# A change to a kernel

A Trainium2 kernel in raw Bass. Each change is traced through the code before it is run; then its result is given, and at the end why.

## The inputs

From the reference program:

~~~python
kernel_name = 'mk_adaln_ffn_d4_seqx_r4_2518c5'
~~~

The reference program's inputs, by name, type and shape:

~~~text
x: float32 [4, 512, 512]
fside_BxSxS_0: float32 [4, 512, 512]
cond_512: float32 [4, 128]
L0_cond_w: float32 [512]
L0_cond_u: float32 [512]
L0_ffn_w1: float32 [2048, 512]
L0_ffn_b1: float32 [2048]
L0_ffn_ln_g: float32 [2048]
L0_ffn_ln_b: float32 [2048]
L0_ffn_w2: float32 [512, 2048]
L0_ffn_b2: float32 [512]
L1_cond_w: float32 [512]
L1_cond_u: float32 [512]
L1_ffn_w_up: float32 [1024, 512]
L1_ffn_w_down: float32 [512, 1024]
L2_cond_w: float32 [512]
L2_cond_u: float32 [512]
L2_ffn_W_gate: float32 [8, 512]
L2_ffn_w_gate_proj: float32 [8, 512, 256]
L2_ffn_w_up_proj: float32 [8, 512, 256]
L2_ffn_w_down_proj: float32 [8, 256, 512]
L3_cond_w: float32 [512]
L3_cond_u: float32 [512]
L3_ffn_SU_ug: float32 [512]
L3_ffn_SU_dp: float32 [2048]
L3_ffn_Wscale_ug: float32 [4096]
L3_ffn_Wscale_dp: float32 [512]
L3_ffn_W_up: float32 [2048, 512]
L3_ffn_W_gate: float32 [2048, 512]
L3_ffn_W_down: float32 [512, 2048]
~~~

## The kernel

This version passes the check below. Parts that the changes do not touch are left out, as marked.

~~~python
from contextlib import ExitStack
import concourse.bass as bass
from concourse import mybir
F32 = mybir.dt.float32
F32R = mybir.dt.float32r
BF16 = mybir.dt.bfloat16
U32 = mybir.dt.uint32
ALU = mybir.AluOpType
ACT = mybir.ActivationFunctionType
AXIS = mybir.AxisListType
ds = bass.ds
P = 128
LAYERS = 4
BATCH, TIME, CH = 4, 512, 512
TOK = BATCH * TIME
CT = CH // P
TILES = TOK // P
TPB = TIME // P
UNITS = CT * BATCH
FF0, FF1, FF3 = 2048, 1024, 2048
# ... lines 21 to 29 left out
EXP_LN_TABLES = "natural_log_exp_and_others"
BACK = 3
class Event:
    def __init__(self, sem, step, per=1):
        self.sem, self.step, self.per, self.base = sem, step, per, 0
    def after(self, i):
        return i * (self.step // self.per) + (self.base + self.step)
def pipeline(eng, schedule, n, unroll=2, back=BACK, peel=0):
    schedule = [entry if len(entry) == 3 else entry + (1,) for entry in schedule]
    deepest = max(lag for _, lag, _ in schedule)
    back *= max(every for _, _, every in schedule)
    lead = -(-max(deepest + back, peel) // unroll) * unroll
    bodies = (n - lead) // unroll
    def step(j, base, u, peeled):
        for op, lag, every in schedule:
            if (u - lag) % every or peeled and not 0 <= j - lag < n:
                continue
            if every == 1:
                op(j - lag, (u - lag) % unroll)
            else:
                number = (u - lag) // every
                op(base(every) + number, number % (unroll // every))
    for j in range(lead):
        step(j, lambda every: 0, j, True)
    if bodies > 0:
        with eng.Fori(0, bodies) as r:
            for u in range(unroll):
                step(r * unroll + (lead + u), lambda every: r * (unroll // every) + lead // every, u, False)
    for j in range(lead + max(bodies, 0) * unroll, n + deepest):
        step(j, lambda every: 0, j, True)
class Core:
    def __init__(self, nc, ctx):
        self.nc, self.ctx, self.events, self.retired = nc, ctx, {}, []
# ... lines 63 to 74 left out
    def dma_event(self, name, tiles=1, slots=2):
        return [self.event(f"{name}{s}", 16, slots * tiles) for s in range(slots)]
    def sb(self, scope, name, shape, dtype):
        return scope.enter_context(self.nc.sbuf_tensor(name, shape, dtype))
    def pair(self, scope, name, shape, dtype):
        return [self.sb(scope, f"{name}{s}", shape, dtype) for s in range(2)]
    def banks(self, scope, name, shape, dtype=F32):
        return scope.enter_context(self.nc.psum_tensor(name, shape, dtype))
# ... lines 83 to 86 left out
def wait_dma(eng, slots, i, slot):
    if isinstance(i, int) and i < 0:
        return
    eng.wait_ge(slots[slot].sem, slots[slot].after(i - slot * slots[slot].per // len(slots)))
def up_to_last(i):
    return min(i, TILES - 1) if isinstance(i, int) else i
# ... lines 93 to 165 left out
class DownTransform:
    def __init__(self, core, scope, src, dst, h, bank, name):
        self.core, self.src, self.dst, self.h, self.bank, self.name = core, src, dst, h, bank, name
        pair = lambda n, dt: core.pair(scope, f"{name}_{n}", [P, CH], dt)
        self.a, self.hi, self.lo, self.out = pair("a", F32), pair("hi", F32R), pair("lo", F32R), pair("out", F32)
        self.loaded, self.stored = core.dma_event(f"{name}_loaded"), core.dma_event(f"{name}_stored")
        self.e = {}
    def E(self, name):
        return self.e.setdefault(name, self.core.event(f"{self.name}_{name}"))
    def on(self, eng, stage):
        return lambda i, slot: stage(eng, i, slot % 2)
# ... lines 177 to 205 left out
        advance(self.e.values(), FF3 // P)
        advance(self.loaded + self.stored, FF3 // P // 2)
class Ternary:
    def __init__(self, core, c, name, raw, parts):
        self.c, self.parts, self.raw = c, parts, raw
        self.loaded = core.dma_event(f"{name}_loaded")
        self.rounded, self.signed = core.event(f"{name}_rounded"), core.event(f"{name}_signed")
    def load(self, eng, i):
        wait(eng, self.signed, i - 2)
        done(eng.dma_start(self.raw[i % 2], self.parts[i][0]), self.loaded[i % 2])
    def round(self, eng, i):
        raw, inv = self.raw[i % 2], self.c["wscale_inv"]
        wait_dma(eng, self.loaded, i, i % 2)
        column = self.parts[i][2]
        done(eng.tensor_scalar(raw, raw, inv[:, column:column + 1], ROUND, ALU.mult, ALU.add), self.rounded)
    def sign(self, eng, i):
        wait(eng, self.rounded, i)
        done(eng.activation(self.parts[i][1], self.raw[i % 2], ACT.Sign, bias=self.c["neg_round"][:, :]),
             self.signed)
    def two_per_step(self, eng, stage):
        def op(i, slot):
            if isinstance(i, int) and 2 * i < len(self.parts):
                stage(eng, 2 * i)
# ... lines 229 to 235 stand in the diff
        self.k_in = core.dma_event(f"wkv{slots}_loaded", slots=slots)
        self.sent = core.dma_event(f"wkv{slots}_stored", slots=slots)
        self.e = {}
        buf = lambda n: [core.sb(scope, f"wkv{layer}_{n}{p}", [P, TIME], F32) for p in range(slots)]
        self.k, self.ek, self.eu, self.ekv = buf("k"), buf("ek"), buf("eu"), buf("ekv")
        self.fd, self.bd, self.fn, self.bn = buf("fd"), buf("bd"), buf("fn"), buf("bn")
    def E(self, name):
        return self.e.setdefault(name, self.core.event(f"wkv_{name}"))
    def on(self, eng, stage):
        return lambda i, slot: stage(eng, i, slot % self.slots)
    def load(self, eng, i, p):
        wait(eng, self.E("num"), i - self.slots)
        done(eng.dma_start(self.k[p][:, :], self.fside[:, ds(i * TIME, TIME)]), self.k_in[p])
    def cap(self, eng, i, p):
        wait_dma(eng, self.k_in, i, p)
        wait(eng, self.E("den"), i - self.slots)
        wait(eng, self.E("scan_d"), i - self.slots)
        wait(eng, self.E("extra_v"), i - self.slots)
        eng.tensor_scalar(self.ek[p][:, :], self.k[p][:, :], 30.0, None, ALU.min)
        done(eng.tensor_scalar(self.eu[p][:, :], self.k[p][:, :], self.u[:, ds(i, 1)], 30.0, ALU.add, ALU.min),
             self.E("capped"))
    def exps(self, eng, i, p):
        if self.gate is None:
            eng.preload_act_table_set(EXP_LN_TABLES)
        wait(eng, self.E("capped"), i)
        eng.activation(self.ek[p][:, :], self.ek[p][:, :], ACT.Exp)
        done(eng.activation(self.eu[p][:, :], self.eu[p][:, :], ACT.Exp), self.E("exps"))
    def products(self, eng, i, p):
        wait(eng, self.E("exps"), i)
        wait(eng, self.E("newton"), i - self.slots)
# ... lines 266 to 274 left out
    def scan_d(self, eng, i, p):
        wait(eng, self.E("exps"), i)
        wait(eng, self.E("ratio"), i - self.slots)
        done(self.scans(eng, i, self.ek[p], self.fd[p], self.bd[p]), self.E("scan_d"))
    def scan_n(self, eng, i, p):
        wait(eng, self.E("ekv"), i)
        wait(eng, self.E("num"), i - self.slots)
        wait_dma(eng, self.sent, i - self.slots, p)
        done(self.scans(eng, i, self.ekv[p], self.fn[p], self.bn[p]), self.E("scan_n"))
    def den(self, eng, i, p):
        fd = self.fd[p][:, :]
        wait(eng, self.E("scan_d"), i)
        done(eng.tensor_tensor(fd, fd, self.bd[p][:, :], ALU.add), self.E("both"))
        wait(eng, self.E("both"), i)
        wait(eng, self.E("extra"), i)
        done(eng.tensor_tensor(fd, fd, self.eu[p][:, :], ALU.add), self.E("den"))
        wait(eng, self.E("den"), i)
        done(eng.tensor_scalar(fd, fd, 1e-8, None, ALU.max), self.E("den_max"))
    def num(self, eng, i, p):
        fn = self.fn[p][:, :]
        wait(eng, self.E("scan_n"), i)
        done(eng.tensor_tensor(fn, fn, self.bn[p][:, :], ALU.add), self.E("both_n"))
        wait(eng, self.E("both_n"), i)
        wait(eng, self.E("extra_v"), i)
# ... lines 299 to 304 stand in the diff
        wait(eng, self.E("ln"), i)
        done(eng.activation(r0, r0, ACT.Exp, scale=-1.0), self.E("recip"))
    def divide(self, eng, i, p):
        fn, bd, r0 = self.fn[p][:, :], self.bd[p][:, :], self.ekv[p][:, :]
        wait(eng, self.E("recip"), i)
        wait(eng, self.E("both"), i)
        done(eng.tensor_tensor(bd, self.fd[p][:, :], r0, ALU.mult), self.E("residual"))
        wait(eng, self.E("residual"), i)
        done(eng.scalar_tensor_tensor(bd, bd, 2.0, r0, ALU.subtract, ALU.mult), self.E("newton"))
        wait(eng, self.E("newton"), i)
        wait(eng, self.E("num"), i)
        done(eng.scalar_tensor_tensor(fn, fn, self.neg_gain[:, ds(i, 1)], bd, ALU.mult, ALU.mult), self.E("ratio"))
    def gated(self, eng, i, p):
        fn = self.fn[p][:, :]
        wait(eng, self.E("ratio"), i)
        done(eng.tensor_tensor(fn, self.gate[:, ds(i * TIME, TIME)], fn, ALU.mult), self.E("gated"))
    def store(self, eng, i, p):
        wait(eng, self.E("ratio") if self.gate is None else self.E("gated"), i)
        done(eng.dma_start(self.out[:, ds(i * TIME, TIME)], self.fn[p][:, :]), self.sent[p])
    def stored(self, eng):
        for p in range(self.slots):
            wait_dma(eng, self.sent, UNITS - self.slots + p, p)
    def finish(self):
        advance(self.e.values(), UNITS)
        advance(self.k_in + self.sent, UNITS // self.slots)
def front(core, c, d, z_out, down_mid):
    nc = core.nc
    SLOTS = 4
    W12, WUD = FF0 // 4, FF1 // 4
# ... lines 334 to 337 left out
    with ExitStack() as s:
        gate = core.sb(s, "gate", [P, CT * TOK], F32)
        w = Wkv(core, s, c, d["fside"], z_out, 0, SLOTS, gate)
# ... lines 341 to 348 left out
        tern = Ternary(core, c, "tern1", staging,
                       [(d["w12"][:, 0, k:k + PART], c["w1t"][:, k:k + PART], 0) for k in range(0, CT * FF0, PART)])
        NP = len(tern.parts)
        block = s.enter_context(nc.Block())
        @block.sync
        def _(eng):
# ... lines 355 to 364 left out
            pipeline(eng, [(w.on(eng, w.load), 0), (load_x, 0), (dt.on(eng, dt.load), 0), (load_raw, 0),
                           (dt.on(eng, dt.store), 1), (w.on(eng, w.store), 3)], UNITS, SLOTS, SLOTS)
            for k in range(NP):
                tern.load(eng, k)
# ... lines 369 to 371 left out
        def _(eng):
# ... lines 373 to 379 left out
            pipeline(eng, [(abs_sum, 1), (dt.on(eng, dt.product), 1)], UNITS, SLOTS, SLOTS)
        @block.scalar
        def _(eng):
            def gates(i, slot):
                if isinstance(i, int) and i == 1:
                    wait(eng, x_in, 0)
                    for k in range(CT):
                        done(eng.activation(gate[:, k * TOK:(k + 1) * TOK], c["x"][:, k, :], ACT.Sigmoid), gate_done)
                    eng.preload_act_table_set(EXP_LN_TABLES)
# ... lines 389 to 392 left out
            pipeline(eng, [(absolute, 0), (w.on(eng, w.exps), 0), (dt.on(eng, dt.high), 0), (gates, 0),
                           (dt.on(eng, dt.evacuate), 1), (w.on(eng, w.recip), 1)], UNITS, SLOTS, SLOTS)
            for k in range(NP):
                tern.sign(eng, k)
        @block.gpsimd
        def _(eng):
# ... lines 399 to 401 left out
            pipeline(eng, [(gated, 3), (w.on(eng, w.products), 0), (w.on(eng, w.num), 1)], UNITS, SLOTS, SLOTS)
        @block.vector
        def _(eng):
            pipeline(eng, [(w.on(eng, w.cap), 0), (w.on(eng, w.scan_n), 1), (dt.on(eng, dt.low), 1),
                           (w.on(eng, w.scan_d), 0), (w.on(eng, w.den), 1), (w.on(eng, w.divide), 2)],
# ... lines 407 to 413 left out
            for k, total in ((0, P * CT * FF0), (2, P * CT * FF1)):
# ... lines 415 to 419 left out
            for k in range(NP):
                tern.round(eng, k)
    w.finish()
    dt.finish()
def layer0(core, c, d, z_in, w, tern):
# ... lines 425 to 428 left out
    FT = FF0 // P
    PEEL = len(tern.parts) // 2
# ... lines 431 to 433 left out
    with ExitStack() as s:
# ... lines 435 to 437 left out
        a, n, qt2 = pair("a", FF0), pair("n", FF0), pair("qt2_", FF0, BF16)
        y = pair("y", CH)
        junk = core.sb(s, "l0_junk", [P, FF0], BF16)
        ss1, m1, rr1, mr1, iv1, c1, dq1 = (col(x) for x in ("ss1", "m1", "rr1", "mr1", "iv1", "c1", "dq1"))
        mean, ss2, rstd, ss3, m3 = (col(x) for x in ("mean", "ss2", "rstd", "ss3", "m3"))
        rr3, mr3, iv3, c3, dq3 = (col(x) for x in ("rr3", "mr3", "iv3", "c3", "dq3"))
        rows = {k: core.sb(s, f"l0_row_{k}", [P, w], F32) for k, w in (("b1", FF0), ("g", FF0), ("b", FF0), ("b2", CH))}
        p_z = core.banks(s, "l0_pz", [P, CH])
        p_t = core.banks(s, "l0_pt", [P, CH])
        p_a = core.banks(s, "l0_pa", [P, FF0])
# ... lines 448 to 454 left out
        def _(eng):
            for k in rows:
                done(eng.dma_start(rows[k][:, :], d[f"l0_{k}"].to_broadcast([P, rows[k].shape[1]])), rows_in)
            def load(i, p):
                wait(eng, E("rows_of_z"), i - 2)
                done(eng.dma_start(t3(z[p][:, :]), z_in.rearrange("p (k t) -> p k t", k=CT)[:, :, ds(i * P, P)]),
                     z_loaded[p])
            pipeline(eng, [(tern.two_per_step(eng, tern.load), 0), (load, 0), (w.on(eng, w.load), 0),
                           (w.on(eng, w.store), 1)], TILES, peel=PEEL)
            w.stored(eng)
        @block.tensor
        def _(eng):
            def rows_of_z(i, p):
# ... lines 468 to 473 left out
                done(last, E("rows_of_z"))
            def cols_of_q1(i, p):
# ... lines 476 to 479 left out
                done(last, E("cols_of_q1"))
            def up(i, p):
# ... lines 482 to 485 left out
                for m in range(FF0 // 512):
                    for k in range(CT):
                        last = eng.matmul(p_a[:, m * 512:(m + 1) * 512], qt1[p][:, k * P:(k + 1) * P],
                                          w1[:, k * FF0 + m * 512:k * FF0 + (m + 1) * 512],
                                          start=(k == 0), stop=(k == CT - 1))
                done(last, E("up"))
            def cols_of_q2(i, p):
                wait(eng, E("qm2"), i)
                wait(eng, E("a"), up_to_last(i + 2))
                for k in range(FT):
                    last = eng.transpose(p_a[:, k * P:(k + 1) * P], n[p][:, k * P:(k + 1) * P], c["ident"][:, :])
                done(last, E("cols_of_q2"))
            def down(i, p):
                wait(eng, E("qt2a"), i)
                wait(eng, E("qt2b"), i)
                wait(eng, E("y"), i - 1)
                wait(eng, tern.signed, W2_PARTS - 1)
                for k in range(FT):
                    last = eng.matmul(p_y[:, :], qt2[p][:, k * P:(k + 1) * P], w2[:, k * CH:(k + 1) * CH],
                                      start=(k == 0), stop=(k == FT - 1))
                done(last, E("down"))
            def cols_of_y(i, p):
                wait(eng, E("y"), i)
                wait(eng, E("x"), i - 1)
# ... lines 510 to 516 stand in the diff
                wait(eng, E("rows_of_z"), i)
                wait(eng, E("rr1_v"), i - 2)
                wait(eng, E("ss2"), i - 1)
                done(eng.activation(junk[:, 0:CH], p_z[:, :], ACT.Square, accum_out=ss1[p][:, :]), E("ss1"))
            def q1_cols(i, p):
                wait(eng, E("cols_of_q1"), i)
                wait(eng, E("up"), i - 2)
                done(eng.activation(qt1[p][:, :], p_t[:, :], ACT.Identity, bias=c["neg_round"][:, :]), E("qt1"))
            def silu(i, p):
                wait(eng, E("a"), i)
                done(eng.activation(a[p][:, :], a[p][:, :], ACT.Silu), E("silu"))
            def gelu(i, p):
                wait(eng, E("silu"), i)
                wait(eng, E("mean"), i - 2)
                done(eng.activation(a[p][:, :], a[p][:, :], ACT.Gelu, accum_out=mean[p][:, :]), E("gelu"))
            def squares2(i, p):
                wait(eng, E("mean"), i)
                wait(eng, E("rstd_v"), i - 2)
                wait(eng, E("ss3"), i - 2)
                wait(eng, E("ss1"), i)
                done(eng.activation(junk[:, :], a[p][:, :], ACT.Square, bias=mean[p][:, :], accum_out=ss2[p][:, :]),
                     E("ss2"))
            def squares3(i, p):
                wait(eng, E("n"), i)
                wait(eng, E("rr3_v"), i - 2)
                wait(eng, E("ss1"), up_to_last(i + 2))
                wait(eng, E("ss2"), up_to_last(i + 1))
                done(eng.activation(junk[:, :], n[p][:, :], ACT.Square, accum_out=ss3[p][:, :]), E("ss3"))
            def q2_cols(i, p):
                wait(eng, E("cols_of_q2"), i)
# ... lines 547 to 554 stand in the diff
                wait(eng, E(name + "_v"), i)
                done(eng.tensor_tensor(out[p][:, :], out[p][:, :], c["minus_half"][:, :], ALU.pow), E(name))
            def rsqrt1(i, p):
                rsqrt(rr1, p, i, "rr1")
            def rsqrt2(i, p):
                rsqrt(rstd, p, i, "rstd")
            def rsqrt3(i, p):
                rsqrt(rr3, p, i, "rr3")
# ... lines 563 to 573 stand in the diff
                wait(eng, E(ready), i)
                wait(eng, E(last_use), i - 2)
                done(eng.tensor_scalar(out[p][:, :], ss[p][:, :], 1.0 / width, EPS, ALU.mult, ALU.add), E(name + "_v"))
            def scales(i, p, m, rr, mr, iv, cc, dq, wscale, tag):
                wait(eng, E("rr" + tag), i)
                wait(eng, E("m" + tag), i)
                done(eng.tensor_tensor(mr[p][:, :], m[p][:, :], rr[p][:, :], ALU.mult), E("mr" + tag))
                wait(eng, E("mr" + tag), i)
                done(eng.tensor_scalar(mr[p][:, :], mr[p][:, :], EPS, 1.0 / 127.0, ALU.max, ALU.mult), E("mc" + tag))
                wait(eng, E("mc" + tag), i)
                done(eng.reciprocal(iv[p][:, :], mr[p][:, :]), E("iv" + tag))
                wait(eng, E("dq_used" + tag), i - 2)
                done(eng.tensor_tensor(dq[p][:, :], mr[p][:, :], wscale, ALU.mult), E("dq" + tag))
                wait(eng, E("iv" + tag), i)
                done(eng.tensor_tensor(cc[p][:, :], iv[p][:, :], rr[p][:, :], ALU.mult), E("c" + tag))
            e["dq_used1"], e["dq_used3"] = E("a"), E("y")
            def max1(i, p):
                wait(eng, E("rows_of_z"), i)
                wait(eng, E("mr1"), i - 2)
                wait(eng, E("ss1"), i)
                done(eng.tensor_reduce(m1[p][:, :], p_z[:, :], AXIS.X, ALU.max, apply_absolute_value=True), E("m1"))
                mean_square(rr1, ss1, CH, i, p, "ss1", "rr1", "c1")
            def quant1(i, p):
                scales(i, p, m1, rr1, mr1, iv1, c1, dq1, c["wscales"][:, 0:1], "1")
                wait(eng, E("c1"), i)
                wait(eng, E("cols_of_q1"), i - 2)
                done(eng.tensor_scalar(qm1[p][:, :], p_z[:, :], c1[p][:, :], ROUND, ALU.mult, ALU.add), E("qm1"))
            def biased(i, p):
                wait(eng, E("up"), i)
                wait(eng, E("dq1"), i)
                wait(eng, E("t"), i - 2)
                done(eng.scalar_tensor_tensor(a[p][:, :], p_a[:, :], dq1[p][:, :], rows["b1"][:, :], ALU.mult, ALU.add),
                     E("a"))
            def negative_mean(i, p):
                wait(eng, E("gelu"), i)
                done(eng.tensor_scalar(mean[p][:, :], mean[p][:, :], -1.0 / FF0, None, ALU.mult), E("mean"))
            def deviation(i, p):
                mean_square(rstd, ss2, FF0, i, p, "ss2", "rstd", "t")
            def centred(i, p):
                wait(eng, E("rstd"), i)
                wait(eng, E("cols_of_q2"), i - 2)
                done(eng.tensor_scalar(n[p][:, :], a[p][:, :], mean[p][:, :], rstd[p][:, :], ALU.add, ALU.mult), E("t"))
            def max3(i, p):
# ... lines 617 to 624 stand in the diff
                done(eng.tensor_scalar(n[p][:, :], n[p][:, :], c3[p][:, :], ROUND, ALU.mult, ALU.add), E("qm2"))
            def q2_cols(i, p):
                wait(eng, E("cols_of_q2"), i)
                wait(eng, E("down"), i - 2)
                done(eng.tensor_scalar(qt2[p][:, FF0 // 2:], p_a[:, FF0 // 2:], -ROUND, None, ALU.add), E("qt2b"))
            def y_out(i, p):
                wait(eng, E("down"), i)
                wait(eng, E("cols_of_y"), i - 2)
                done(eng.scalar_tensor_tensor(y[p][:, :], p_y[:, :], dq3[p][:, :], rows["b2"][:, :], ALU.mult, ALU.add),
                     E("y"))
            def residual(i, p):
# ... lines 636 to 645 stand in the diff
def layer1(core, c, d, ratio, w, down_mid, down_full):
    nc = core.nc
    e = {}
    def E(name):
        return e.setdefault(name, core.event(f"row_{name}"))
    OT = FF1 // P
    r_in = core.dma_event("row_ratio")
    with ExitStack() as s:
        pair = lambda n, w, dt=F32: core.pair(s, f"l1_{n}_", [P, w], dt)
        col = lambda n: core.pair(s, f"l1_{n}_", [P, 1], F32)
        rt, gate, z, zh, zl = pair("rt", CH), pair("gate", CH), pair("z", CH), pair("zh", CH, F32R), pair("zl", CH, F32R)
        qm1, qt1 = pair("qm1_", CH), pair("qt1_", CH, BF16)
        relu, h, hh, hl = pair("relu", FF1), pair("h", FF1), pair("hh", FF1, F32R), pair("hl", FF1, F32R)
        qm2, qt2, y = pair("qm2_", FF1), pair("qt2_", FF1, BF16), pair("y", CH)
        m1, iv1, c1, dq1, ds1 = (col(x) for x in ("m1", "iv1", "c1", "dq1", "ds1"))
        m2, iv2, c2, dq2 = (col(x) for x in ("m2", "iv2", "c2", "dq2"))
        p_z = core.banks(s, "l1_pz", [P, CH])
        p_t = core.banks(s, "l1_pt", [P, CH])
        p_u = core.banks(s, "l1_pu", [P, FF1])
        p_g = core.banks(s, "l1_pg", [P, FF1])
        p_y = core.banks(s, "l1_py", [P, CH])
        p_x = p_t
        p_h = core.banks(s, "l1_ph", [P, CH])
# ... lines 669 to 681 left out
        def _(eng):
# ... lines 683 to 687 left out
            pipeline(eng, [(load, 0), (w.on(eng, w.load), 0), (dt.on(eng, dt.load), 0), (dt.on(eng, dt.store), 1),
                           (w.on(eng, w.store), 1)], TILES)
# ... lines 690 to 692 left out
        def _(eng):
            def hadamard_z(i, p):
# ... lines 695 to 703 left out
                done(last, E("rows_of_z"))
            def cols_of_q1(i, p):
# ... lines 706 to 710 left out
                done(last, E("cols_of_q1"))
            def up(i, p):
# ... lines 713 to 719 left out
                done(last, E("up"))
# ... lines 721 to 731 left out
            def cols_of_q2(i, p):
# ... lines 733 to 736 left out
                done(last, E("cols_of_q2"))
            def down(i, p):
# ... lines 739 to 743 left out
                done(last, E("down"))
            def cols_of_y(i, p):
# ... lines 746 to 750 left out
                done(last, E("cols_of_y"))
            pipeline(eng, [(down, 3), (hadamard_z, 0), (cols_of_q2, 2), (cols_of_q1, 0),
                           (up, 0), (cols_of_y, 3), (dt.on(eng, dt.product), 0), (hadamard_h, 1)], TILES)
        @block.scalar
        def _(eng):
            def split_z(i, p):
                wait(eng, E("z"), i)
                wait(eng, E("rows_of_z"), i - 2)
                wait(eng, E("zl"), i - 2)
                done(eng.activation(zh[p][:, :], z[p][:, :], ACT.Copy), E("zh"))
            def round1(i, p):
                wait(eng, E("c1"), i)
                wait(eng, E("cols_of_q1"), i - 2)
                done(eng.activation(qm1[p][:, :], p_z[:, :], ACT.Identity, bias=c["pos_round"][:, :],
                                    scale=c1[p][:, :]), E("qm1"))
            def q1_cols(i, p):
                wait(eng, E("cols_of_q1"), i)
                wait(eng, E("up"), i - 2)
                done(eng.activation(qt1[p][:, :], p_t[:, :], ACT.Identity, bias=c["neg_round"][:, :]), E("qt1"))
            def relu_h(i, p):
                wait(eng, E("up"), i)
# ... lines 772 to 777 left out
            def round2(i, p):
                wait(eng, E("c2"), i)
                wait(eng, E("cols_of_q2"), i - 2)
                done(eng.activation(qm2[p][:, :], p_g[:, :], ACT.Identity, bias=c["pos_round"][:, :],
                                    scale=c2[p][:, :]), E("qm2"))
            def y_out(i, p):
                wait(eng, E("down"), i)
                wait(eng, E("cols_of_y"), i - 2)
                done(eng.activation(y[p][:, :], p_y[:, :], ACT.Identity, scale=dq2[p][:, :]), E("y"))
            def gate_row(i, p):
                wait(eng, E("x_copy"), i)
                done(eng.activation(gate[p][:, :], gate[p][:, :], ACT.Sigmoid), E("gate"))
            pipeline(eng, [(gate_row, 0), (split_z, 0), (dt.on(eng, dt.high), 0), (dt.on(eng, dt.evacuate), 1), (w.on(eng, w.exps), 0), (round2, 2), (round1, 0), (y_out, 3),
                           (q1_cols, 0), (w.on(eng, w.recip), 1), (relu_h, 0)], TILES)
        @block.gpsimd
        def _(eng):
            def gated(i, p):
                wait_dma(eng, r_in, i, p)
                wait(eng, E("zl"), i - 2)
                wait(eng, E("gate"), i)
                done(eng.tensor_tensor(z[p][:, :], gate[p][:, :], rt[p][:, :], ALU.mult), E("z"))
# ... lines 799 to 802 left out
            pipeline(eng, [(gated, 0), (w.on(eng, w.products), 0), (w.on(eng, w.num), 0), (square, 0)], TILES)
        @block.vector
        def _(eng):
# ... lines 806 to 817 left out
            def x_copy(i, p):
                wait(eng, E("z"), i - 2)
                done(eng.tensor_copy(t3(gate[p][:, :]), x_tile(i)), E("x_copy"))
            def low_z(i, p):
                wait(eng, E("zh"), i)
                wait(eng, E("rows_of_z"), i - 2)
                done(eng.tensor_tensor(zl[p][:, :], z[p][:, :], zh[p][:, :].bitcast(F32), ALU.subtract), E("zl"))
            def quant1(i, p):
                wait(eng, E("rows_of_z"), i)
# ... lines 827 to 838 left out
            def quant2(i, p):
# ... lines 840 to 844 left out
            def q2_cols(i, p):
                wait(eng, E("cols_of_q2"), i)
                wait(eng, E("down"), i - 2)
                done(eng.tensor_scalar(qt2[p][:, :], p_u[:, :], -ROUND, None, ALU.add), E("qt2"))
            def residual(i, p):
                wait(eng, E("cols_of_y"), i)
# ... lines 851 to 854 left out
            pipeline(eng, [(x_copy, 0), (w.on(eng, w.cap), 0), (low_h, 1), (residual, 4), (low_z, 0), (dt.on(eng, dt.low), 0), (quant2, 2),
                           (quant1, 0), (w.on(eng, w.scan_d), 0), (q2_cols, 2), (w.on(eng, w.scan_n), 0),
                           (w.on(eng, w.den), 0), (w.on(eng, w.divide), 1)], TILES)
    advance(e.values(), TILES)
    advance(r_in, TILES // 2)
# ... lines 860 to 862 left out
class Chain:
    def __init__(self, core, name, length):
        self.event, self.length, self.n = core.event(name), length, 0
# ... lines 866 to 870 left out
class LayerInput:
    def __init__(self, core, scope, c, d, layer, ratio, weights_t, banks):
        self.core, self.c, self.d, self.layer, self.ratio, self.weights_t = core, c, d, layer, ratio, weights_t
        self.zhi = core.sb(scope, f"zhi{layer}", [P, CT, TOK], F32R)
        self.zlo = core.sb(scope, f"zlo{layer}", [P, CT, TOK], F32R)
        self.g = core.pair(scope, f"in{layer}_g", [P, TIME], F32)
        self.banks = banks
        self.ratio_in = [core.event(f"in_ratio{b}", 16) for b in range(BATCH)]
        self.const_in = core.event(f"in{layer}_constants", 16)
        self.e = {}
        if layer == 2:
            self.wg = core.sb(scope, "rt_wg", [P, CT, EXPERTS], F32)
            self.wgh = core.sb(scope, "rt_wgh", [P, CT, EXPERTS], F32R)
            self.wgl = core.sb(scope, "rt_wgl", [P, CT, EXPERTS], F32R)
            self.index = core.sb(scope, "rt_index", [P, EXPERTS], F32)
            self.logit_t = core.sb(scope, "rt_logit_t", [EXPERTS, TIME], F32)
            self.weight_t = core.sb(scope, "rt_weight_t", [EXPERTS, TIME], F32)
            small = lambda n, w, dt=F32: core.sb(scope, f"rt_{n}", [P, TPB, w], dt)
            self.top, self.top_i, self.top_f, self.score = (small("top", 8), small("top_i", 8, U32),
                                                            small("top_f", 8), small("score", 8))
            self.first, self.second, self.pair2 = small("first", 8), small("second", 8), small("pair2", 2)
            self.mx, self.total, self.inv, self.sum2, self.inv2 = (small(n, 1) for n in
                                                                   ("mx", "total", "inv", "sum2", "inv2"))
            self.chain = Chain(core, "rt_chain", 20)
            self.sent = core.event("rt_weights_sent", 16)
        else:
            self.H = core.sb(scope, "in3_H", [P, 1, CT, CT, P], F32R)
            self.H_built, self.H_last = core.event("hadamard_built"), 6
            self.su = core.sb(scope, "in3_su", [P, CT], F32)
    def E(self, name):
        return self.e.setdefault(name, self.core.event(f"in{self.layer}_{name}"))
    def on(self, eng, stage):
        return lambda i, slot: stage(eng, i) if isinstance(i, int) and i < BATCH else None
# ... lines 904 to 918 left out
    def gate_and_round(self, eng, i):
        def gate(n):
            wait(eng, self.E("z_low"), n - 2)
            done(eng.activation(self.g[n % 2][:, :], self.x(n // CT)[:, n % CT, :], ACT.Sigmoid), self.E("gate"))
        if i == 0:
            gate(0)
        for n in range(i * CT, (i + 1) * CT):
            if n + 1 < BATCH * CT:
                gate(n + 1)
# ... lines 928 to 990 left out
    def z(self, eng, i):
        wait(eng, self.ratio_in[i], 0)
        for n in range(i * CT, (i + 1) * CT):
            k, g = n % CT, self.g[n % 2][:, :]
            ratio, low, x = self.high(i)[:, k, :].bitcast(F32), self.low(i)[:, k, :], self.x(i)[:, k, :]
            wait(eng, self.E("gate"), n)
# ... lines 997 to 1050 left out
def gated_ffn(core, c, d, layer, ratio, weights_t):
# ... lines 1052 to 1054 left out
        return e.setdefault(name, core.event(f"ffn_{name}", step, per))
    N, U = NCHUNK * BATCH, 2 * BATCH
    w_in, w2_in = E("weights_loaded", 16, BATCH), core.dma_event("ffn_down_loaded", BATCH)
    row_in = core.dma_event("ffn_row_loaded")
    consts = core.event("ffn_constants", 16)
    w_hi, w_lo = E("weights_hi", BATCH, BATCH), E("weights_lo", BATCH, BATCH)
    with ExitStack() as s:
        raw = core.sb(s, f"ffn{layer}_raw", [P, WCOLS], F32)
        wh = core.pair(s, f"ffn{layer}_wh", [P, WCOLS], F32R)
        wl = core.pair(s, f"ffn{layer}_wl", [P, WCOLS], F32R)
        hf = core.pair(s, f"ffn{layer}_h", [P, TIME], F32)
        hh = [core.pair(s, f"ffn{layer}_hh{t}_", [P, TIME], F32R) for t in range(HT)]
        hl = [core.pair(s, f"ffn{layer}_hl{t}_", [P, TIME], F32R) for t in range(HT)]
        if layer == 2:
            rows = core.pair(s, "ffn2_rows", [P, TIME], F32)
        else:
            ws = core.sb(s, "ffn3_ws", [P, 2, NCHUNK, HT], F32)
            su = core.sb(s, "ffn3_su", [P, NCHUNK, HT], F32)
            gate_s = core.sb(s, "ffn3_gate_scale", [P, NCHUNK, BATCH], F32)
            up_s = core.sb(s, "ffn3_up_scale", [P, NCHUNK, BATCH], F32)
            gate_c = core.pair(s, "ffn3_gate_chunk", [P, HT], F32)
            out_s = core.sb(s, "ffn3_out_scale", [P, CT], F32)
        p_g = [core.banks(s, f"ffn{layer}_pg{t}", [P, TIME]) for t in range(HT)]
# ... lines 1078 to 1084 stand in the diff
            return parts[slot // BATCH][:, at:at + P]
        @block.sync
        def _(eng):
            inp.loads(eng)
            if layer == 3:
                done(eng.dma_start(ws[:, :, :, :].rearrange("p a b t -> p (a b t)"), d["wscale_ug"]), consts)
                done(eng.dma_start(su[:, :, :].rearrange("p b t -> p (b t)"), d["su_dp"]), consts)
                done(eng.dma_start(out_s[:, :], d["wscale_dp"]), consts)
            def load_row(i, slot):
                if isinstance(i, int) and i < BATCH:
                    wait(eng, inp.sent, i)
                wait(eng, E("h1"), i - 2)
                done(eng.dma_start(rows[slot % 2][:, :], weights_t[ds(i, 1), :].to_broadcast([P, TIME])),
                     row_in[slot % 2])
            def load(i, slot):
                if slot % BATCH:
                    return
                wait(eng, w_hi, i - BATCH)
                wait(eng, w_lo, i - BATCH)
                if layer == 2:
                    done(eng.dma_start(raw[:, :], d["moe"][ds(i * (P // BATCH), P), :]), w_in)
                else:
                    done(eng.dma_start(raw[:, 0:2 * GU], d["gated"][ds(i * (P // BATCH), P), :]), w_in)
# ... lines 1108 to 1114 left out
            pipeline(eng, [(load, 0)] + extra, N, U)
# ... lines 1116 to 1118 left out
        def _(eng):
            def high(i, slot):
# ... lines 1121 to 1125 left out
                wait(eng, E("down"), i - U + BATCH - 1)
                done(eng.activation(wh[slot // BATCH][:, :], raw[:, :], ACT.Copy), w_hi)
            def silu(i, slot):
                for t in range(HT):
                    wait(eng, E(f"gate{t}"), i)
# ... lines 1131 to 1137 left out
                    done(eng.activation(hf[t][:, :], p_g[t][:, :], ACT.Silu, scale=scale), E(f"silu{t}"))
                for t in range(HT):
                    wait(eng, E(f"h{t}"), i)
                    wait(eng, E("down"), i - 2)
                    wait(eng, E(f"hl{t}"), i - 2)
                    done(eng.activation(hh[t][slot % 2][:, :], hf[t][:, :], ACT.Copy), E(f"hh{t}"))
            if w:
                pipeline(eng, [(inp.on(eng, inp.gate_and_round), 1), (high, 1),
                               (inp.on(eng, inp.logits_out), 2), (inp.on(eng, inp.exp), 2),
                               (silu, BATCH), (inp.on(eng, inp.weights_out), 2),
                               (w.on(eng, w.exps), 2, 2), (w.on(eng, w.recip), 3, 2)], N, U)
            else:
                pipeline(eng, [(inp.on(eng, inp.gate_and_round), 1), (high, 1),
                               (inp.on(eng, inp.round_transformed), 2), (silu, BATCH)], N, U)
        @block.gpsimd
        def _(eng):
# ... lines 1154 to 1164 left out
            if w:
                pipeline(eng, [(low, 1), (w.on(eng, w.products), 2, 2), (low_h, BATCH), (w.on(eng, w.num), 3, 2)], N, U)
            else:
                pipeline(eng, [(low, 1), (low_h, BATCH)], N, U)
        @block.tensor
        def _(eng):
            def gate_up(i, slot):
# ... lines 1172 to 1175 left out
                for t in range(HT):
                    for which, ps, free, ev in (("gate", p_g[t], f"silu{t}", f"gate{t}"), ("up", p_u[t], f"h{t}", f"up{t}")):
# ... lines 1178 to 1185 left out
            def down(i, slot):
# ... lines 1187 to 1191 left out
                for o in range(CT):
                    n = 0
                    for k in range(HT):
                        for w, h in ((wh, hh), (wh, hl), (wl, hh)):
                            last = eng.matmul(p_o[:, o, :], chunk_w(w, slot, "down", k, o), h[k][slot % 2][:, :],
                                              start=(n == 0), stop=(n == 3 * HT - 1))
                            n += 1
                done(last, E("down"))
            pipeline(eng, [(inp.on(eng, inp.logits if layer == 2 else inp.fwht), 2), (gate_up, BATCH)]
                     + ([(inp.on(eng, inp.cols), 2)] if layer == 2 else []) + [(down, BATCH + 1)], N, U)
        @block.vector
        def _(eng):
# ... lines 1204 to 1212 left out
            def hidden(i, slot):
# ... lines 1214 to 1220 left out
                for t in range(HT):
                    wait(eng, E(f"up{t}"), i)
                    wait(eng, E(f"silu{t}"), i)
# ... lines 1224 to 1234 left out
            def add(i, slot):
                tb = slot % BATCH
                x = c["x"][:, :, tb * TIME:(tb + 1) * TIME]
                wait(eng, E("down"), i)
# ... lines 1239 to 1246 left out
            if w:
                pipeline(eng, [(inp.on(eng, inp.z), 1), (inp.on(eng, inp.route), 2), (hidden, BATCH), (add, BATCH + 1),
                               (w.on(eng, w.cap), 2, 2), (w.on(eng, w.scan_d), 2, 2), (w.on(eng, w.scan_n), 3, 2),
                               (w.on(eng, w.den), 3, 2), (w.on(eng, w.divide), 3, 2)], N, U)
            else:
                pipeline(eng, [(inp.on(eng, inp.z), 1), (inp.on(eng, inp.low_transformed), 2), (hidden, BATCH),
# ... lines 1253 to 1262 left out
def build(nc, d, out):
    ctx = ExitStack()
    with ctx:
        core = Core(nc, ctx)
        ratio = nc.dram_tensor("ratio", [P, LAYERS * CT * TOK], F32).ap()
        down_mid, down_full = (nc.dram_tensor(n, [FF3, CH], F32).ap() for n in ("down3_mid", "down3_full"))
        weights_t = nc.dram_tensor("router_weights", [EXPERTS * BATCH, TIME], F32).ap()
        d = dict(d, down3=down_full)
        sb = lambda n, shape, dt=F32: core.sb(ctx, n, shape, dt)
        c = {
            "ident": sb("ident", [P, P]), "ones": sb("ones", [P, P]),
            "neg_round": sb("neg_round", [P, 1]), "pos_round": sb("pos_round", [P, 1]),
            "minus_half": sb("minus_half", [P, 1]),
            "u16": sb("u16", [P, LAYERS * CT]), "u64": sb("u64", [P, LAYERS * CT, BATCH]),
            "decay": sb("decay", [P, LAYERS * CT, BATCH]), "neg_gain": sb("neg_gain", [P, LAYERS * CT, BATCH]),
            "wscales": sb("wscales", [P, 4]), "wscale_inv": sb("wscale_inv", [P, 4]),
            "H128": sb("H128", [P, P], F32R),
            "x": sb("x", [P, CT, TOK]),
        }
        for n in ("u64", "decay", "neg_gain"):
            c[n + "f"] = c[n][:, :, :].rearrange("p a b -> p (a b)")
        def of_layer(layer):
            return ratio[:, layer * CT * TOK:(layer + 1) * CT * TOK]
        setup_tables(core, c, d)
        ternary = ExitStack()
        c["wut"] = core.sb(ternary, "wut", [P, CT * FF1], BF16)
        c["wdt"] = core.sb(ternary, "wdt", [P, CT * FF1], BF16)
        with ExitStack() as s:
            c["w1t"] = core.sb(s, "w1t", [P, CT * FF0], BF16)
            c["w2t"] = core.sb(s, "w2t", [P, CT * FF0], BF16)
            front(core, c, d, of_layer(0), down_mid)
            PART = 1024
# ... lines 1295 to 1301 stand in the diff
        for prefix in ("row_", "down_", "wkv2_", "wkv4_"):
            core.retire(prefix)
        c["ratio3"] = of_layer(3)
        for layer in (2, 3):
            gated_ffn(core, c, d, layer, of_layer(layer), weights_t)
        with nc.Block() as block:
            @block.sync
            def _(eng):
                sent = core.event("out_sent", 16)
                done(eng.dma_start(out, c["x"][:, :, :].rearrange("p k t -> p (k t)")), sent)
                wait(eng, sent, 0)
def kernel(**inputs):
    import numpy as np
    import concourse.bacc as bacc
    from concourse.bass_utils import run_bass_kernel_spmd
    I = {k: np.asarray(v) for k, v in inputs.items()}
    def on_partitions(a):
        return np.ascontiguousarray(a.reshape(a.shape[0] // P, P, -1).transpose(1, 0, 2).reshape(P, -1))
    def column(a):
        return np.ascontiguousarray(a.reshape(-1, P).T)
    def chunked(gate, up):
        parts = [w.reshape(NCHUNK, CT, P, CHUNK).transpose(0, 2, 1, 3).reshape(NCHUNK * P, GU) for w in (gate, up)]
        return parts
# ... lines 1325 to 1332 left out
    arrays = {
        "x": on_partitions(I["x"].reshape(TOK, CH).T),
        "fside": on_partitions(I["fside_BxSxS_0"].reshape(TOK, CH).T),
# ... lines 1336 to 1362 left out
~~~

## The check

Each version is built for the chip and then run in the instruction-level simulator with its race detector on. The run must end, and the outputs must be finite and agree with the reference within bounds. A version can fail by a data race, a semaphore race, a deadlock, NaN or inf, wrong values, a read of memory that it has not written, or a refusal by the build. The simulator fills memory that was never written with NaN and refuses most reads of bytes that still belong to an earlier tile. The race detector takes semaphore waits and drains, with what follows from them, as order. Queue order serves between TensorE's matmuls and transposes, except in the row-tile case below; on another engine it does not order a compute instruction's write after an earlier compute instruction's read, whatever the distance. It also counts as data races, when nothing orders them, two engines on one PSUM bank and 32-partition quadrant, reads included; two matmuls from different row tiles of one tiling mode into one bank and quadrant; and two Pool instructions in which different Q7 cores both read or both write the same 16 partitions, the cores being counted from each operand's start partition. A wait on an engine's compute instruction covers its earlier compute instructions. Most reads of SBUF or PSUM bytes last written under another tensor's name are refused, padding included.

## Change 1, to the kernel above

~~~diff
--- before.py
+++ after.py
@@ -229,7 +229,8 @@
                 stage(eng, 2 * i + 1)
         return op
 class Wkv:
-    def __init__(self, core, scope, c, fside, out, layer, slots, gate=None):
+    def __init__(self, core, scope, c, fside, out, layer, slots, gate=None, recip_apart=False):
+        self.recip_apart = recip_apart
         self.core, self.fside, self.out, self.slots, self.gate = core, fside, out, slots, gate
         of_layer = lambda t: t[:, layer * UNITS:(layer + 1) * UNITS]
         self.u, self.decay, self.neg_gain = of_layer(c["u64f"]), of_layer(c["decayf"]), of_layer(c["neg_gainf"])
@@ -299,6 +300,8 @@
         done(eng.tensor_tensor(fn, fn, self.k[p][:, :], ALU.add), self.E("num"))
     def recip(self, eng, i, p):
         r0 = self.ekv[p][:, :]
+        if self.recip_apart:
+            eng.preload_act_table_set(EXP_LN_TABLES)
         wait(eng, self.E("den_max"), i)
         wait(eng, self.E("scan_n"), i)
         done(eng.activation(r0, self.fd[p][:, :], ACT.Ln), self.E("ln"))
@@ -510,7 +513,7 @@
                 for k in range(CT):
                     last = eng.transpose(p_x[:, k * P:(k + 1) * P], y[p][:, k * P:(k + 1) * P], c["ident"][:, :])
                 done(last, E("cols_of_y"))
-            pipeline(eng, [(rows_of_z, 0), (down, 3), (cols_of_q1, 0), (up, 0), (cols_of_y, 3), (cols_of_q2, 2)], TILES)
+            pipeline(eng, [(rows_of_z, 0), (cols_of_q1, 0), (up, 0), (down, 3), (cols_of_q2, 2), (cols_of_y, 3)], TILES)
         @block.scalar
         def _(eng):
             def squares1(i, p):
@@ -547,8 +550,8 @@
                 wait(eng, E("down"), i - 2)
                 done(eng.activation(qt2[p][:, 0:FF0 // 2], p_a[:, 0:FF0 // 2], ACT.Identity,
                                     bias=c["neg_round"][:, :]), E("qt2a"))
-            pipeline(eng, [(tern.two_per_step(eng, tern.sign), 0), (squares1, 0), (w.on(eng, w.exps), 0), (squares3, 2), (q1_cols, 0),
-                           (w.on(eng, w.recip), 1), (silu, 0), (gelu, 0), (squares2, 0), (q2_cols, 2)], TILES, peel=PEEL)
+            pipeline(eng, [(tern.two_per_step(eng, tern.sign), 0), (squares1, 0), (squares3, 2), (q2_cols, 3), (q1_cols, 0),
+                           (w.on(eng, w.exps), 0), (silu, 0), (gelu, 0), (squares2, 0), (w.on(eng, w.recip), 0)], TILES, peel=PEEL)
         @block.gpsimd
         def _(eng):
             def rsqrt(out, p, i, name):
@@ -563,11 +566,12 @@
             def gain(i, p):
                 wait(eng, E("t"), i)
                 done(eng.tensor_tensor(n[p][:, :], n[p][:, :], rows["g"][:, :], ALU.mult), E("gain"))
+            def shift(i, p):
                 wait(eng, E("gain"), i)
                 done(eng.tensor_tensor(n[p][:, :], n[p][:, :], rows["b"][:, :], ALU.add), E("n"))
             wait(eng, rows_in, 3)
-            pipeline(eng, [(rsqrt2, 1), (rsqrt1, 0), (gain, 1), (w.on(eng, w.products), 0), (rsqrt3, 2),
-                           (w.on(eng, w.num), 0)], TILES)
+            pipeline(eng, [(rsqrt1, 0), (gain, 1), (rsqrt3, 2), (w.on(eng, w.products), 0), (shift, 1),
+                           (w.on(eng, w.num), 0), (rsqrt2, 0)], TILES)
         @block.vector
         def _(eng):
             def mean_square(out, ss, width, i, p, ready, name, last_use):
@@ -617,8 +621,8 @@
                 wait(eng, E("n"), i)
                 wait(eng, E("mr3"), i - 2)
                 done(eng.tensor_reduce(m3[p][:, :], n[p][:, :], AXIS.X, ALU.max, apply_absolute_value=True), E("m3"))
+                mean_square(rr3, ss3, FF0, i, p, "ss3", "rr3", "c3")
             def quant2(i, p):
-                mean_square(rr3, ss3, FF0, i, p, "ss3", "rr3", "c3")
                 scales(i, p, m3, rr3, mr3, iv3, c3, dq3, c["wscales"][:, 1:2], "3")
                 wait(eng, E("c3"), i)
                 wait(eng, E("ss3"), i)
@@ -636,10 +640,11 @@
                 wait(eng, E("cols_of_y"), i)
                 done(eng.tensor_tensor(x_tile(i), x_tile(i), t3(p_x[:, :]), ALU.add), E("x"))
             wait(eng, rows_in, 3)
-            pipeline(eng, [(tern.two_per_step(eng, tern.round), 0), (w.on(eng, w.cap), 0), (max1, 0), (centred, 1), (w.on(eng, w.scan_d), 0), (quant1, 0),
-                           (max3, 2), (y_out, 3), (w.on(eng, w.den), 1), (biased, 0), (residual, 3),
-                           (w.on(eng, w.divide), 1), (quant2, 2), (w.on(eng, w.scan_n), 0), (negative_mean, 0),
-                           (q2_cols, 2), (deviation, 0)], TILES, peel=PEEL)
+            pipeline(eng, [(tern.two_per_step(eng, tern.round), 0), (centred, 1), (max1, 0), (quant1, 0),
+                           (w.on(eng, w.cap), 0), (max3, 2), (w.on(eng, w.divide), 1), (biased, 0),
+                           (w.on(eng, w.scan_d), 0), (w.on(eng, w.scan_n), 0), (quant2, 2), (w.on(eng, w.den), 0),
+                           (y_out, 3), (negative_mean, 0), (q2_cols, 2), (residual, 3), (deviation, 0)],
+                     TILES, peel=PEEL)
     advance(e.values(), TILES)
     advance(z_loaded, TILES // 2)
     w.finish()
@@ -1078,7 +1083,7 @@
         p_u = [core.banks(s, f"ffn{layer}_pu{t}", [P, TIME]) for t in range(HT)]
         p_o = core.banks(s, f"ffn{layer}_po", [P, CT, TIME])
         inp = LayerInput(core, s, c, d, layer, ratio, weights_t, p_o)
-        w = Wkv(core, s, c, d["fside"], c["ratio3"], 3, 1) if layer == 2 else None
+        w = Wkv(core, s, c, d["fside"], c["ratio3"], 3, 1, recip_apart=True) if layer == 2 else None
         block = s.enter_context(nc.Block())
         def chunk_w(parts, slot, which, k, o):
             at = {"gate": k * CHUNK, "up": GU + k * CHUNK, "down": 2 * GU + k * CH}[which] + o * P
@@ -1295,7 +1300,7 @@
             parts = [(d["w12"][:, 1, k:k + PART], c["w2t"][:, k:k + PART], 1) for k in range(0, CT * FF0, PART)]
             for j, name in enumerate(("wut", "wdt")):
                 parts += [(d["wud"][:, j, k:k + PART], c[name][:, k:k + PART], 2 + j) for k in range(0, CT * FF1, PART)]
-            layer0(core, c, d, of_layer(0), Wkv(core, s, c, d["fside"], of_layer(1), 1, 2),
+            layer0(core, c, d, of_layer(0), Wkv(core, s, c, d["fside"], of_layer(1), 1, 2, recip_apart=True),
                    Ternary(core, c, "tern2", [t[:, :] for t in core.pair(s, "tern2_raw", [P, PART], F32)], parts))
         with ternary, ExitStack() as s:
             layer1(core, c, d, of_layer(1), Wkv(core, s, c, d["fside"], of_layer(2), 2, 2), down_mid, down_full)
~~~

### Trace

1. Hunks in order.
- `Wkv.__init__` gains `recip_apart`; `recip` gains an optional `preload_act_table_set(EXP_LN_TABLES)`.
- Layer0 tensor: `down` moves behind `up`, `cols_of_q2` goes before `cols_of_y` (banks `p_a`, `p_y`, `p_x`).
- Layer0 scalar: `q2_cols` lag 2 to 3, `recip` lag 1 to 0, `exps` after `q1_cols`.
- Pool: `gain` split into `gain` and `shift`; `rsqrt2` lag 1 to 0, last.
- Vector: `mean_square(rr3, ...)` moves from `quant2` to `max3`; new order, with `den` at lag 0.
- Two `Wkv(...)` calls (layer0 and layer 2 of the ffn) pass `recip_apart=True`.

2. Loop bounds. Scalar: deepest lag 3, back 3, peel 8, so lead is 8; 16 tiles give 4 bodies of two, and the tail is j=16..18. In the loop the smallest index for `q2_cols` is 5, its `i - 2` is 3. Pool: lead 6, 5 bodies, tail 16..17. Tern parts: 8 for w2 plus 4+4, so PEEL is 8 and all 16 are integer-indexed within the peeled steps. `down(0)` at step 3 needs the w2 parts; parts 0..7 are signed by scalar step 3, first in that step. Parity stays i%2 for each op.

3. Does step j close a cycle? Vector `centred(j-1)` needs `rstd(j-1)`, the last Pool op of step j-1, fed by `deviation(j-1)`, and `cols_of_q2(j-3)` of tensor step j-1. `max1(j)` needs rows and `ss1(j)`, first on scalar after the tern op. `quant1(j)` needs `rr1(j)`, first on Pool. Then `cap(j)` uses only (j-2) events. `max3(j-2)` needs `n(j-2)`, from `shift` at Pool step j-1, and now `ss3(j-2)`. `squares3(j-2)` waits for `n(j-2)`, `ss1(j)`, `ss2(j-1)`: all earlier. That closes the moved `mean_square`.

4. `divide(j-1)` needs `recip(j-1)`, last on scalar at step j-1, fed by `den_max(j-1)`; it also needs `num(j-1)` from Pool step j-1. `biased(j)` needs `up(j)`, which needs `qt1(j)`; scalar reaches `q1_cols(j)` after `q2_cols(j-3)`, whose `cols_of_q2(j-3)` ran at tensor step j-1. `scan_d(j)` needs `exps(j)`, which needs `cap(j)`, already issued. `scan_n(j)` needs `ekv(j)`: Pool reaches `products(j)` after `gain(j-1)` and `rsqrt3(j-2)`, the latter fed by `max3(j-2)` above. The store of j-2 waits for `divide(j-2)` from vector step j-1. No cycle so far.

5. Remaining vector ops. `quant2(j-2)` needs `rr3(j-2)`, before `products(j)` on Pool. `y_out(j-3)` needs `down(j-3)`, which waits for `qt2a(j-3)` (scalar step j, before `q1_cols`) and `qt2b(j-3)` (vector step j-1). `negative_mean(j)` needs `gelu(j)`, which needs `a(j)`. Vector `q2_cols(j-2)` needs `cols_of_q2(j-2)`, fed by `qm2(j-2)` and `a(j)`. `residual(j-3)` needs `cols_of_y(j-3)`, issued after it. `squares2(j)` needs `mean(j)`; `recip(j)` follows and needs `den(j)`, issued before `negative_mean`. Hence no wait points at a later position.

6. Tail: at j=16 `squares3(14)` waits for `ss1(15)`, `ss2(15)` by `up_to_last`; at 17 `squares3(15)` likewise; at 18 `q2_cols(15)` on scalar precedes `down(15)` and `cols_of_y(15)`. Sync's `store(15)` at 16 matches `divide(15)` at 16. The counts end at 16.

7. `p_a`: is the next `up` still ordered behind both reads? Before, `down(j-3)`, with its waits on `qt2a` and `qt2b`, stood ahead of `up(j)`. Now it does not, and lines 482 to 485 are left out. `up(j)` overwrites what `cols_of_q2(j-3)` wrote and scalar `q2_cols(j-3)` reads. Four hidden lines stand before the matmul loop, so explicit waits there may exist; the printed lines do not settle this. The reverse direction is closed by `wait(eng, E("a"), up_to_last(i + 2))`. The two `q2_cols` take banks 0-1 and 2-3, so no bank is shared by readers.

8. `n`: `gain` and `shift` are in-place on Pool, with `wait(eng, E("gain"), i)` in `shift`. Between them come `rsqrt3` and `products`, which touch other buffers. The next `centred` on that slot waits for `cols_of_q2(i-2)`. `quant2` overwrites `n` after `ss3(i)` and `c3(i)`, the latter after `m3`.

9. `rr3` is now written earlier: the wait on `c3(i-2)` covers both `mr3` and `c3` reads of that slot. `ss3` reuse waits for `rr3_v(i-2)`. `mean` reuse: `gelu(i)` follows `a(i)`, which waits for `t(i-2)`, the reader. `dq3(i)` waits for `y(i-2)`, issued in the previous step although `y_out` moved behind `quant2`.

10. `junk`: `squares1(j)` waits for `ss2(j-1)`, which covers `ss3(j-3)`; `squares3(j-2)` waits for `ss1(j)`; `squares2(j)` for `ss1(j)`. In the tail, `squares3(15)` waits for `n(15)`; `shift(15)` follows `rsqrt3(14)` on Pool at step 16, and that waited on `rr3_v(14)`, hence `ss3(14)`.

11. Wkv at two slots: `ekv` is overwritten by `Ln` after `scan_n(i)`, and refilled by `products` after `newton(i-2)`. `fd`, `bd` are refilled after `ratio(i-2)`, `fn` after `num` and `sent` of i-2. `k` is reloaded after `num(i-2)`, whose chain includes `extra_v` and the cap. Lines 266 to 274 are unchanged. Each `sent[p]` has one store in flight, as `scan_n` waited for the last.

12. Tables: `Silu` and `Gelu` now stand between `exps` and `recip`, so `Ln` needs another set. "ScalarE: Activation LUTs" says a function missing from the active set gives a wrong result without a fault, and that one named set has both exp and ln. The preload in `recip` names that set immediately before `Ln` and `Exp`. In the ffn the same line applies; layer1 keeps the old path with an unchanged schedule.

13. Weighing: the only opening is the `p_a` overwrite by `up(j)`, which would be a data race if no unseen wait orders it behind both reads. The move of scalar `q2_cols` ahead of `q1_cols` is coherent with `up` carrying such a wait. Everything printed closes, deadlock included. The riskiest printed new access is `Ln`'s write into `ekv` at lag 0, closed by `wait(eng, self.E("scan_n"), i)`. The forecast is a pass.

Verdict before the run: it passes the check (chance of passing: 84 in 100).

### Result

The version passed the check.

## Why change 1 passed

A near version deadlocked:

~~~text
DeadlockException: Deadlock detected!
simulate(): machine quiescent with 6 timeline(s) still parked — deadlock:
  Core 0: DVE waits for PL, PL waits for DVE.
  The program has branches, so an instruction said to be still to come may never run.
  Core 0: DVE is stuck at I-2967 (EventSemaphore, just before kernel.py:274): wkv_ekv (Sem141) is 18 and must be >= 19. PL I-2656 (TensorTensor, kernel.py:267) would add 1, but comes 2 instructions after I-2653, where PL is stuck; 23 more instructions would add to it.
[cut]
~~~

From that version to this one:

~~~diff
--- before.py
+++ after.py
@@ -622,6 +622,6 @@
                 wait(eng, E("mr3"), i - 2)
                 done(eng.tensor_reduce(m3[p][:, :], n[p][:, :], AXIS.X, ALU.max, apply_absolute_value=True), E("m3"))
+                mean_square(rr3, ss3, FF0, i, p, "ss3", "rr3", "c3")
             def quant2(i, p):
-                mean_square(rr3, ss3, FF0, i, p, "ss3", "rr3", "c3")
                 scales(i, p, m3, rr3, mr3, iv3, c3, dq3, c["wscales"][:, 1:2], "3")
                 wait(eng, E("c3"), i)
~~~

The order in layer0 could most easily have broken at the Pool op `rsqrt3`. Pool now issues `rsqrt3` of tile j-2 before `products` of unit j. The Vector queue issues `scan_n` of unit j, with `wait(eng, self.E("ekv"), i)`, before `quant2` of tile j-2. The count that releases `rsqrt3` must therefore come from a Vector op ahead of `scan_n`. Here `mean_square(rr3, ss3, FF0, i, p, "ss3", "rr3", "c3")` stands in `max3`, which precedes `scan_n`. Its input `ss3` comes from `squares3`, whose waits on `n`, `ss1` and `ss2` do not lead back to the stuck ops.

The near version leaves that call in `quant2`. DVE then waits with `wkv_ekv` at 18, needing 19, and never reaches `quant2`. PL is stuck two instructions before the TensorTensor that would add 1. The front phase used 16 counts, so 19 is unit 2, at step 2, where `rsqrt3` first runs, on tile 0. The message does not name PL's wait; it is likely `rr3_v`.

The deciding rule, from the code's queue orders and the message: a stuck wait blocks everything behind it on its engine, so the two engines must not each wait for an op behind the other's wait.

On a chip. No chip run of this version is shown, and a pass in the simulator leaves that open.

The trace in hindsight. Steps 3 and 4 decided it: step 3 puts the `mean_square` in `max3`, and step 4 notes that Pool reaches `products(j)` after `rsqrt3(j-2)`, "the latter fed by `max3(j-2)`". That is the link the near version breaks, though the trace did not say what the old place would cause.

Step 3 has one false phrase: "Then `cap(j)` uses only (j-2) events". `cap` also has `wait_dma(eng, self.k_in, i, p)`, the load of unit j itself. That load waits for `num` of j-2, so no cycle follows.

Step 7 rested on left-out lines in `up`. The pass settles the doubt for the checker: no race on `p_a` was reported. Which line orders it stays unseen. Steps 8, 9 and 11 on reuse agree with the pass.

To carry over. When ops on two in-order queues are reordered, check for each blocking wait that the producer's own inputs are issued ahead of any wait, on the other queue, that depends on what follows; start with the first step at which the lagged op runs.
